# A change to a kernel

A Trainium2 kernel in raw Bass. Each change is traced through the code before it is run; then its result is given, and at the end why.

## The inputs

From the reference program:

~~~python
kernel_name = 'mk_audio_tower_d1_tok_audfeat256_r4_3b5fea'
~~~

The reference program's inputs, by name, type and shape:

~~~text
x: float32 [4, 750, 128]
L0_tok_kernel: float32 [3, 128, 64]
L0_tok_bias: float32 [64]
L0_tok_beta: float32 [64]
L0_tok_moving_mean: float32 [64]
L0_tok_moving_var: float32 [64]
L0_attn_Wqkv: float32 [64, 1536]
L0_attn_bqkv: float32 [1536]
L0_attn_W0: float32 [512, 64]
L0_attn_b0: float32 [64]
L0_ffn_w1s: float32 [255, 64]
L0_ffn_b1s: float32 [255]
L0_ffn_w2s: float32 [255, 64, 64]
L0_ffn_b2s: float32 [255, 64]
~~~

## The kernel

This version passes the check below. Parts that the changes do not touch are left out, as marked.

~~~python
from contextlib import ExitStack
import numpy as np
import concourse.bass as bass
from concourse import mybir
B, NIN, CIN = 4, 750, 128
TAPS, D = 3, 64
N = NIN - TAPS + 1
H = 8
NPAIR = H // 2
DEPTH = 8
NODES = 2 ** DEPTH - 1
LEAVES = 2 ** (DEPTH - 1)
P = 128
NT = -(-N // P)
START = [min(t * P, N - P) for t in range(NT)]
DUP = NT * P - N
CLASSES = (1, 2, 0)
CLASS_N = {0: 250, 1: 249, 2: 249}
CLASS_AT = {1: 0, 2: 249, 0: 498}
PSUM_AT = {1: 0, 2: 249, 0: 512}
PARTS = {1: (1, 2), 2: (0,)}
HALF = 125
KST = [CLASS_AT[c] + HALF * h for c in CLASSES for h in range(2)]
TOKEN0 = [3 * HALF * h + c for c in CLASSES for h in range(2)]
TT = B * NT
XP = 125
XB = NIN // XP
# ... lines 28 to 37 left out
G = 32
OVG = 96
STAT = LEAVES * G
SLOTS = STAT + OVG * G
ST_TILES, OV_TILES = STAT // P, OVG * G // P
F_TILES = ST_TILES + OV_TILES
C_ONE, C_H, C_ID = D, D + 1, 2 * D + 1
RW = C_ID + 1
# ... lines 46 to 54 left out
def tower(nc, x, k_tok, bias, beta, mean, var, Wqkv, bqkv, W0, b0, w1s, b1s, w2s, b2s, rows, hbuf, out):
    f32, f16, bf16, i32, u32 = (mybir.dt.float32, mybir.dt.float16, mybir.dt.bfloat16,
# ... lines 57 to 61 left out
    with ctx:
        def sb(name, shape, dt=f32):
            return ctx.enter_context(nc.sbuf_tensor(name, shape, dt))
        def sem(name):
            return ctx.enter_context(nc.semaphore(name))
        w7all = sb("w7", [P, (LEAVES + 1) * E1])
        w7 = w7all[:, 0:LEAVES * E1]
# ... lines 69 to 99 left out
        kk = sb("kk", [P, TAPS, D])
# ... lines 101 to 118 left out
        idh = sb("idh", [P, P], f16)
        tri = sb("tri", [P, P], bf16)
        tri_i = sb("tri_i", [P, P], bf16)
        ones = sb("ones", [P, P], bf16)
        sel = sb("sel", [P, 2])
        valid = sb("valid", [P, NT])
        nm = sb("nm", [P, 4, 2 * NT])
        sm = sb("sm", [P, 4, 2 * NT])
        at = sb("at", [P, 8, 2 * NT])
        ln1 = sb("ln1", [P, 2, 4, NT])
        ln2 = sb("ln2", [P, 4, NT])
        slot = sb("slot", [P, TT], i32)
        slf = sb("slf", [P, NT])
        beyond = sb("beyond", [P, NT, 3])
        leaf = sb("leaf", [P, 6])
        leaf16 = sb("leaf16", [P, 2, 6], f16)
        one16 = sb("one16", [P, 2], f16)
        ogi = sb("ogi", [P, 2], i32)
        (c_thr, c_jm, c_j32, c_last, c_new, c_cap, c_d0, c_d1, c_cnt, c_grp, c_on, c_dn, c_up, c_end, c_w, c_n1, c_a,
         c_mid, c_new0) = [slice(n, n + 1) for n in range(19)]
        col = sb("col", [P, 19])
        db = sb("db", [P, 2], bf16)
        pathb = sb("pathb", [P, LEAVES], bf16)
        pathr = sb("pathr", [P, LEAVES], bf16)
        pth = sb("pth", [P, 3, LEAVES])
        giota = sb("giota", [P, LEAVES])
        ind = sb("ind", [P, OVG], bf16)
        gw = sb("gw", [P, 4, DEPTH])
# ... lines 147 to 152 stand in the diff
        xs = va[:, 0:NX * 4 * RW].rearrange("p (r t c) -> p r t c", r=NX, t=4)
        z0 = NX * 4 * RW
        wy = va[:, z0:z0 + 2 * DEPTH * D].rearrange("p (r c) -> p r c", r=2)
        yv = va[:, z0 + 2 * DEPTH * D:z0 + 2 * DEPTH * D + 2 * DEPTH * E1].rearrange(
            "p (r h l o) -> p r h l o", r=2, h=2, o=E1)
        xsT = qk[:].rearrange("p j n -> p (j n)")[:, 0:3 * 512].rearrange("p (r c) -> p r c", r=3)
        NO = 12
        yo = pre[:, 0:NO * D].rearrange("p (r c) -> p r c", r=NO)
# ... lines 161 to 166 stand in the diff
        def banks(k):
            return k + 3 * max(0, k - ST_TILES)
        (s_par, s_w, s_bq, s_w0, s_w1, s_b1, s_tab, s_low, s_fill, s_id, s_segs) = [
            sem(n) for n in ("params_in", "wqkv_in", "bq_in", "w0_in", "w1_in",
                             "b1_in", "table_in", "low_table_in", "rows_filled", "consts_ready", "rows_written")]
        (s_sgn, s_xtp, s_xtc, s_cv, s_h, s_hn, s_sum, s_rs, s_xn, s_hi, s_xhl, s_xhp, s_xhT, s_wh, s_wq, s_bnb, s_kq,
         s_hb) = [sem(n) for n in (
            "signs", "x_blocks_T", "x_blocks_copied", "conv_done", "bn_scaled", "h_ready", "ln_sums", "ln_rstd", "ln_x",
            "x_hi", "x_lo", "xhat_T", "xhat_copied", "wq_hi", "wq_split", "bn_rows", "kq_ready", "h_plus_b0")]
        (s_full, s_fa, s_fd, s_score, s_exp, s_first, s_pf, s_max, s_qc, s_kc, s_lo, s_prod, s_mhi, s_ch, s_cl, s_cb) = [sem(n) for n in (
            "bank_filled", "bank_freed_by_act", "bank_freed_by_dve", "scores", "exps", "first_qk_out", "first_qk", "maxima", "qk_hi_q", "qk_hi_k", "qk_lo", "qk_prod",
            "vw0_hi", "bias_row_hi", "bias_row_lo", "bias_rows")]
        s_hw = [sem(f"h_rows_written{g}") for g in range(B)]
        s_hr = [sem(f"h_rows_in{b}") for b in range(B)]
        s_xin = [sem(f"x_in{b}") for b in range(B)]
        s_xsr = [sem(f"rows_in{r}") for r in range(NX)]
        s_outr = [sem(f"out_written{r}") for r in range(NO)]
        s_st = [sem(f"stacks_in{r}") for r in range(3)]
        (s_dd, s_ex, s_at, s_wyv, s_hy, s_h2, s_c2, s_ss2, s_xh2, s_mt, s_gelu) = [sem(n) for n in (
            "diag_shifted", "diag_exp", "at_ready", "av_weighted", "av_added", "h2_sums", "ln2_squares", "ln2_sumsq",
            "xhat2_ready", "leaf_of_token", "gelu_done")]
# ... lines 188 to 195 stand in the diff
            def link(ins):
                n[0] += 1
                ins.then_inc(s, 1)
                engine.wait_ge(s, n[0])
            return link
        NU = B * NPAIR
        AHEAD = 2
        LASTB = NU - NPAIR
        FIRST = [("xb", 2), ("xb", 3), ("cv", 1)]
        def fills(u, i):
            b, ph = u // NPAIR - 1, u % NPAIR
            f = []
            if 1 <= u <= NU and i < 3:
                f.append(("d", u - 1, i))
            if u + AHEAD < NU and 3 <= i <= 6:
                f.append(("q" if i < 5 else "k", u + AHEAD, 2 - i % 2))
            f += {(0, 2): [("wt", 0)], (0, 8): [("wm", 0)], (0, 10): [("wt", 1)], (1, 1): [("xh", 1)],
                  (1, 8): [("wm", 1)], (1, 10): [("wt", 2)], (1, 11): [("cv", 2)], (2, 8): [("wm", 2)], (2, 9): [("cb", 0)],
                  (2, 11): [("cv", 3)], (3, 8): [("xh", 2)], (3, 10): [("w1", 0)], (4, 6): [("xh", 3)]}.get((u, i), [])
            if 0 <= b < B - 1 and ph < 2 and i in (7, 9, 11):
                f.append(("yt", b, 3 * ph + (i - 7) // 2))
            if u == NU - 2:
                f += {4: [("yp", LASTB, 0)], 6: [("yp", LASTB, 1)], 8: [("yp", LASTB + 1, 0)],
                      10: [("yp", LASTB + 1, 1)]}.get(i, [])
            if u == NU - 1:
                f += {5: [("t", b, 0)], 6: [("t", b, 1)], 7: [("L", b, 0)], 8: [("L", b, 1)], 9: [("yp", u - 1, 0)],
                      10: [("A", b, 0)], 11: [("yp", u - 1, 1)]}.get(i, [])
# ... lines 223 to 272 left out
        def _(sp):
# ... lines 274 to 285 left out
            sp.dma_start(b0r[:], b0.partition_broadcast(P)).then_inc(s_b0, 16)
# ... lines 287 to 289 left out
            sp.dma_start(w1T[D:D + 1, 0:NODES], b1s.unsqueeze(0)).then_inc(s_b1, 16)
# ... lines 291 to 301 left out
            def h_in(b, groups):
# ... lines 303 to 305 left out
                for t in range(NT):
                    m = min(HALF, CLASS_N[CLASSES[t // 2]] - HALF * (t % 2))
                    r0 = b * N + TOKEN0[t]
                    sp.dma_start(xrow[0:m, b * NT + t, C_H:C_ID], hbuf[r0:r0 + 3 * m - 2:3, :]).then_inc(s_hr[b], 16)
            wv = w2s.rearrange("n d o -> d n o")
            for w in range(NU):
# ... lines 312 to 340 left out
                if w == 5:
                    sp.dma_start(rows.rearrange("(t p) c -> p t c", p=P),
                                 zrow[:].unsqueeze(1).to_broadcast([P, F_TILES, RW])).then_inc(s_fill, 16)
                if w == 7:
                    sp.dma_start(w7[0:D, :].rearrange("p (n o) -> p n o", o=E1)[:, :, 0:D],
                                 wv[:, LEAVES - 1:, :]).then_inc(s_tab, 16)
                    sp.wait_ge(s_z7, 1)
                    sp.dma_start(w7[D:D + 1, :].rearrange("p (n o) -> p n o", o=E1)[:, :, 0:D],
                                 b2s[LEAVES - 1:, :].unsqueeze(0)).then_inc(s_tab, 16)
            sp.wait_ge(s_score, 2 * NT * NU)
            tv = wlow.rearrange("p (e o) -> p e o", o=E1)[:, :, 0:D]
            bv = b2s.unsqueeze(0)
            for rows_, src in ((slice(0, D), wv), (slice(D, D + 1), bv)):
                if src is bv:
                    sp.wait_ge(s_zl, LOWZ)
# ... lines 356 to 364 left out
            def load_rows(k):
                if k >= NX:
                    for t in range(4 * (k - NX), 4 * (k - NX) + 4):
                        sp.wait_ge(s_outr[t % NO], 16 * (t // NO + 1))
                sp.dma_start(xs[:, k % NX], rv[:, 4 * k:4 * k + 4, :]).then_inc(s_xsr[k % NX], 16)
            for k in range(ST_TILES // 4):
                load_rows(k)
            sp.wait_ge(s_goff, 1)
            groups = sp.value_load(nact[0:1, 0:1], min_val=0, max_val=OVG)
            for k in range(ST_TILES // 4, F_TILES // 4):
                with sp.If(groups > 4 * (4 * k - ST_TILES)):
                    load_rows(k)
            for k in range(ST_TILES - NO, ST_TILES):
                sp.wait_ge(s_outr[k % NO], 16 * (k // NO + 1))
            for m in range(ST_TILES // 4, F_TILES // 4):
                with sp.If(groups > 4 * (4 * m - ST_TILES)):
                    for k in range(4 * m, 4 * m + 4):
                        sp.wait_ge(s_outr[k % NO], 16 * (k // NO + 1))
        @block.gpsimd
        def _(pool):
# ... lines 385 to 394 left out
            link(gp.tensor_scalar(bnp[:, 0:1], par[:, 3:4], BN_EPS, 1.0, ALU.add, ALU.mult))
            link(gp.tensor_tensor(bnp[:, 2:3], bnp[:, 0:1], half[0:D, 0:1], ALU.pow))
            link(gp.tensor_tensor(bnp[:, 1:2], par[:, 0:1], par[:, 2:3], ALU.subtract))
            link(gp.tensor_tensor(bnp[:, 1:2], bnp[:, 1:2], bnp[:, 2:3], ALU.mult))
            link(gp.tensor_tensor(bnp[:, 1:2], bnp[:, 1:2], par[:, 1:2], ALU.add))
            link(gp.tensor_scalar(bnp[:, 0:1], bnp[:, 2:3], 4.0, 0.0, ALU.mult, ALU.add))
            pool.sem_inc(s_bnp, 1)
# ... lines 402 to 428 left out
            link(gp.tensor_scalar(beyond[:, :, 2], valid[:], -float(BIG), float(BIG), ALU.mult, ALU.add))
            link(gp.memset(zrow[:, C_ID:C_ID + 1].bitcast(i32), BIG))
# ... lines 431 to 441 left out
            def h_bias(b):
                if b == 0:
                    pool.wait_ge(s_b0, 16)
                pool.wait_ge(s_hr[b], 16 * NT)
                hv = xrow[0:XP, b * NT:(b + 1) * NT, C_H:C_ID]
                gp.tensor_tensor(hv, hv, b0r[0:XP].unsqueeze(1).to_broadcast([XP, NT, D]), ALU.add).then_inc(s_hb, 1)
            def token_numbers():
                for t in range(TT):
                    b, j = divmod(t, NT)
                    gp.iota(xrow[:, t, C_ID:C_ID + 1].bitcast(i32), pattern=[[0, 1]], base=b * N + TOKEN0[j],
# ... lines 452 to 454 left out
                pool.sem_inc(s_z7, 1)
            def path_matrix():
                gp.iota(giota[:], pattern=[[1, LEAVES]], base=0, channel_multiplier=0,
# ... lines 458 to 461 left out
                link(gp.memset(col[:, c_w], float(LEAVES)))
                for lv in range(1, DEPTH):
                    link(gp.affine_select(out=col[:, c_w], in_=col[:, c_w], compare_op=ALU.is_ge,
                                          fill=float(LEAVES // 2 ** lv), base=2 ** lv - 2, pattern=[[0, 1]],
                                          channel_multiplier=-1))
                link(gp.tensor_tensor(col[:, c_a], col[:, c_n1], col[:, c_w], ALU.mult))
                link(gp.tensor_scalar(col[:, c_a], col[:, c_a], -float(LEAVES), 1.0, ALU.add, ALU.mult))
                link(gp.tensor_scalar(col[:, c_mid], col[:, c_w], 0.5, 0.0, ALU.mult, ALU.add))
                link(gp.tensor_tensor(col[:, c_mid], col[:, c_mid], col[:, c_a], ALU.add))
                link(gp.tensor_tensor(col[:, c_end], col[:, c_w], col[:, c_a], ALU.add))
                for n, (c, f) in enumerate(((c_a, -1.0), (c_mid, 2.0), (c_end, -1.0))):
                    link(gp.tensor_scalar(pth[:, n, :], giota[:], col[:, c], f, ALU.is_ge, ALU.mult))
                link(gp.tensor_tensor(pth[:, 0, :], pth[:, 0, :], pth[:, 1, :], ALU.add))
                link(gp.tensor_tensor(pth[:, 0, :], pth[:, 0, :], pth[:, 2, :], ALU.add))
                link(gp.affine_select(out=pathb[:], in_=pth[:, 0, :], compare_op=ALU.is_ge, fill=0.0, base=LEAVES - 2,
                                      pattern=[[0, LEAVES]], channel_multiplier=-1))
                link(gp.tensor_scalar(pathr[:], pathb[:], 0.5, 1.0, ALU.is_ge, ALU.mult))
# ... lines 479 to 481 left out
            def leaf_columns():
                pool.wait_ge(*freed["w1", 0])
                pool.wait_ge(s_b1, 16)
                link(gp.tensor_copy(w1_columns(w7, slice(0, LEAVES)), w1T[:, LEAVES - 1:NODES]))
                pool.sem_inc(s_wc, 1)
            def low_columns():
                for e0, lvs in LOW:
                    m, k = 2 ** lvs[-1], len(lvs)
                    for i, lv in enumerate(lvs):
                        n = 2 ** lv
                        last = gp.tensor_copy(
                            w1_columns(wlow, slice(e0 + i, e0 + m * k, k)).rearrange("p (n r) -> p n r", n=n),
                            w1T[:, n - 1:2 * n - 1].unsqueeze(2).to_broadcast([E1, n, m // n]))
                link(last)
# ... lines 496 to 506 left out
            def qk_prod(w):
# ... lines 508 to 511 left out
                gp.tensor_tensor(qk[:, w % 3, 0:N], q32[:, w % 2, 0:N], k32[:, w % 2, 0:N],
                                 ALU.mult).then_inc(s_prod, 1)
# ... lines 514 to 517 left out
            def add_heads(b, t):
# ... lines 519 to 522 left out
                hv = xrow[0:XP, k, C_H:C_ID]
# ... lines 524 to 527 left out
            def add_pair(w):
# ... lines 529 to 531 left out
                hv = xrow[0:XP, TT - NT:TT, C_H:C_ID]
# ... lines 533 to 536 left out
            def ln2_squares(b):
                pool.wait_ge(s_h2, b + 1)
                bt = slice(b * NT, (b + 1) * NT)
                link(gp.tensor_scalar(ln2[:, 2, :], ln2[:, 0, :], -1.0 / D, 0.0, ALU.mult, ALU.add))
                link(gp.tensor_tensor(cent[:, 0], xrow[:, bt, C_H:C_ID],
                                      ln2[:, 2, :].unsqueeze(2).to_broadcast([P, NT, D]), ALU.add))
                gp.tensor_tensor(sq[:], cent[:, 0], cent[:, 0], ALU.mult).then_inc(s_c2, 1)
            def ln2_rstd(b):
                pool.wait_ge(s_ss2, b + 1)
                link(gp.tensor_scalar(ln2[:, 2, :], ln2[:, 1, :], 1.0 / D, LN_EPS, ALU.mult, ALU.add))
                link(gp.tensor_tensor(ln2[:, 3, :], ln2[:, 2, :], half[:, 0:NT], ALU.pow))
            def ln2_x(b):
                bt = slice(b * NT, (b + 1) * NT)
                gp.tensor_tensor(xrow[:, bt, 0:D], cent[:, 0],
                                 ln2[:, 3, :].unsqueeze(2).to_broadcast([P, NT, D]), ALU.mult).then_inc(s_xh2, 1)
# ... lines 552 to 565 left out
            link(gp.memset(xrow[:, :, C_H:C_ID], 0.0))
# ... lines 567 to 584 left out
                if u == 3:
                    rstd1(3)
                    h_bias(0)
                    h_bias(1)
                if u == 4:
                    leaf_columns()
                if u == 7:
                    h_bias(2)
                    h_bias(3)
                if 0 <= b < B - 1 and ph < 2:
                    for t in range(3 * ph, 3 * ph + 3):
                        add_heads(b, t)
                if u == NU - 2:
                    add_pair(LASTB)
                if 0 <= b < B - 1 and ph == 2:
                    ln2_squares(b)
                if b >= 1 and ph == 3 and b < B - 1:
                    own_slots(b - 1)
                if NU - 2 <= u < NU:
                    add_pair(u - 1)
                if u == NU:
                    ln2_rstd(B - 1)
                    pool.sem_inc(s_rs2, 1)
            own_slots(B - 2)
            pool.wait_ge(s_zl, LOWZ)
            low_columns()
            own_slots(B - 1)
            outf = out.rearrange("b n o -> (b n) o")
# ... lines 613 to 618 stand in the diff
                                      bounds_check=T - 1, oob_is_err=False).then_inc(s_outr[k % NO], 16)
            for k in range(ST_TILES):
                rows_out(k)
            for m in range(ST_TILES // 4, F_TILES // 4):
                with pool.If(groups > 4 * (4 * m - ST_TILES)):
                    for k in range(4 * m, 4 * m + 4):
                        rows_out(k)
        @block.tensor
        def _(pe):
            mm = nc.tensor.matmul
            pe.wait_ge(s_id, 1)
            def take(f):
                if number[f] >= 2:
                    pe.wait_ge(*freed[order[number[f] - 2]])
                return zone(f)
            def x_blocks(b, z):
                pe.wait_ge(s_sgn, b + 1)
                xp = z[:, 0:384].bitcast(bf16).rearrange("p (j n) -> p j n", j=XB)
                for j in range(XB):
                    last = nc.tensor.transpose(xp[:, j, 0:XP], sgn[:, b * XB + j, :], idb[0:XP, 0:XP])
                return last
            def conv(g, z):
                pe.wait_ge(*(freed["xb", g] if g >= 2 else (s_xtc, 2)))
                if g == 0:
                    pe.wait_ge(s_kq, 1)
                for j, (xb, t) in enumerate(LN_GROUPS[g]):
                    for k in range(TAPS):
                        last = mm(z[:, j * D:(j + 1) * D], xT[:, xb, START[t] + k:START[t] + k + P], kq[:, k, :],
                                  start=(k == 0), stop=(k == TAPS - 1))
                return last
            def xhat_T(g, z):
                pe.wait_ge(s_xhl, g + 1)
                xp = z[:, 0:384].bitcast(f16)
                for j in range(NT):
                    last = nc.tensor.transpose(xp[:, j * P:(j + 1) * P], xhl[:, g % 2, j].rearrange("p a d -> p (a d)"),
                                               idh[:])
                return last
            pe.wait_ge(s_bnp, 1)
            for n in range(2):
                last = mm(Z[3][:, 512 + n * D:512 + (n + 1) * D], bnp[:, n:n + 1].to_broadcast([D, P]), idf[0:D, 0:D],
                          start=True, stop=True)
            last.then_inc(s_bnb, 1)
# ... lines 661 to 664 left out
            def project(kind, w, part, z):
# ... lines 666 to 668 left out
                for c in PARTS[part]:
                    r0, g = divmod(base + c, 3)
                    for a in range(2):
                        last = mm(z[:, PSUM_AT[c] % 512:PSUM_AT[c] % 512 + CLASS_N[c]],
                                  wq[:, a, g * H * D + j * P:g * H * D + (j + 1) * P],
                                  xhT[:, r0:r0 + CLASS_N[c]], start=(a == 0), stop=(a == 1))
                return last
            def diagonal(w, n):
# ... lines 677 to 680 left out
                for t in range(2 * n, 2 * n + 2):
                    last = mm(z[0:XP, t:t + NT + 1:NT], qk[:, w % 3, KST[t]:KST[t] + XP], sel[:],
                              start=True, stop=True)
                if n == 2:
                    last.then_inc(s_full, 1)
            def v_weights_T(g):
                z = take(("wt", g))
                for h in range(H):
                    last = nc.tensor.transpose(z[0:D, h * D:(h + 1) * D], wst[0:D, g * H * D + h:(g + 1) * H * D:H],
                                               idf[0:D, 0:D])
                last.then_inc(s_full, 1)
            def v_times_w0(g):
# ... lines 693 to 695 left out
                for h in range(H):
                    last = mm(z[:, h * D:(h + 1) * D], wvT[:, h].rearrange("p a c -> p (a c)"), w0n[:, h, :],
                              start=True, stop=True)
                last.then_inc(s_full, 1)
            def v_bias_w0():
                z = take(("cb", 0))
                pe.wait_ge(s_bq, 32)
                for h in range(H):
                    last = mm(z[0:3, h * D:(h + 1) * D], bqn[0:D, :, h], w0n[:, h, :], start=True, stop=True)
                last.then_inc(s_full, 1)
# ... lines 706 to 716 left out
            def pair_out(w, n):
# ... lines 718 to 720 left out
                for t in range(4 * n, min(4 * n + 4, NT)):
# ... lines 722 to 726 left out
                    last = mm(zt, pick[:, g, 0:XP], cb[:, js], start=False, stop=True)
                last.then_inc(s_full, 1)
# ... lines 729 to 734 left out
            def x2_T(b, n):
                z = take(("t", b, n))
                pe.wait_ge(s_xh2, b + 1)
                for t in range(3):
                    last = nc.tensor.transpose(z[0:E1, t * HALF:(t + 1) * HALF], xrow[0:XP, b * NT + 3 * n + t, 0:E1],
                                               idf[0:XP, 0:XP])
                last.then_inc(s_full, 1)
# ... lines 742 to 755 left out
            def group_prefix(b):
                z = take(("pf", b))
                pe.wait_ge(s_dg, b + 1)
                for n, m in enumerate((tri, tri_i, ones)):
                    mm(z[:, n:n + 1], m[:], db[:, 0:1], start=True, stop=False)
                    last = mm(z[:, n:n + 1], ones[:], db[:, 1:2], start=False, stop=True)
                last.then_inc(s_full, 1)
            def slots(b):
# ... lines 764 to 766 left out
                for t in range(NT):
# ... lines 768 to 770 left out
                    last = mm(zt[:, 0:2], Xt[:, ts], one16[:], start=False, stop=True)
                last.then_inc(s_full, 1)
            def scores(u, i):
# ... lines 774 to 782 left out
                for a in range(2):
                    for c0, c1 in ((0, 512), (512, N)):
                        last = mm(z[0:XP, c0:c1], kst[:, u % 3, a, hd, KST[t]:KST[t] + XP],
                                  qst[:, u % 3, hd, c0:c1], start=(a == 0), stop=(a == 1))
                last.then_inc(s_score, 1)
# ... lines 788 to 826 left out
            pe.wait_ge(s_bn, 1)
# ... lines 828 to 836 left out
            for f in FIRST:
                fill(f)
            for u in range(NU + NPAIR):
                for i in range(2 * NT):
                    if u < NU:
                        scores(u, i)
                    for f in fills(u, i):
                        fill(f)
            pe.wait_ge(*freed["sl", B - 1])
            mm(Z[3][0:32, 512:512 + OVG], ones[:, 0:32], ind[:], start=True, stop=True).then_inc(s_lam, 1)
            tv = wlow.rearrange("p (e o) -> p e o", o=E1)
            pe.wait_ge(s_tab, 16 * 2)
            pe.wait_ge(s_low, 16 * 2 * sum(2 ** (lvs[-1] - lv) for _, lvs in LOW for lv in lvs))
            pe.wait_ge(s_wc, 2)
            pe.wait_ge(s_zl, LOWZ + 1)
            def xs_T(m):
                pe.wait_ge(s_xsr[m % NX], 16 * (m // NX + 1))
                if m >= 2:
                    pe.wait_ge(s_xc, m - 1)
                for t in range(4):
                    last = nc.tensor.transpose(Z[0][0:D + 1, 512 * (m % 2) + t * P:512 * (m % 2) + (t + 1) * P],
                                               xs[:, m % NX, t, 0:D + 1], idf[:])
                last.then_inc(s_xp, 1)
            def tile_ready(k):
                if k % 4 == 0:
                    pe.wait_ge(s_xc, k // 4 + 1)
            def bank_ready(n):
                if n >= ST_TILES + NY:
# ... lines 865 to 870 stand in the diff
                y = y_bank(k)
                xk = xsT[:, k // 4 % 3, (k % 4) * P:(k % 4 + 1) * P]
                mm(y[:, 0], xk, tv[:, T03 + 4 * (k // 4):T03 + 4 * (k // 4) + 4, :], start=True, stop=True)
                mm(y[:, 1, 0:2], xk, tv[:, T45 + 2 * k:T45 + 2 * k + 2, :], start=True, stop=True)
                for g in range(2):
                    gs = slice(2 * G * g, 2 * G * (g + 1))
                    mm(y[gs, 1, 2], xk[:, gs], tv[:, T6 + 2 * k + g, :], start=True, stop=True)
                for g in range(4):
                    gs = slice(G * g, G * (g + 1))
                    last = mm(y[gs, 1, 3], xk[:, gs], w7[:, (4 * k + g) * E1:(4 * k + g + 1) * E1],
                              start=True, stop=True)
# ... lines 882 to 900 stand in the diff
                    mm(y[:, 0:4 * E1], xg, wlow[:, bass.ds(node(g, 4) * (4 * E1) + T03 * E1, 4 * E1)],
                       start=True, stop=True)
                    mm(y[:, 512:512 + 2 * E1], xg, wlow[:, bass.ds(node(g, 2) * (2 * E1) + T45 * E1, 2 * E1)],
                       start=True, stop=True)
                    mm(y[:, 512 + 2 * E1:512 + 3 * E1], xg, wlow[:, bass.ds(node(g, 1) * E1 + T6 * E1, E1)],
# ... lines 906 to 911 stand in the diff
            for k in range(ST_TILES):
                if k % 4 == 0 and k + 4 < ST_TILES:
                    xs_T(k // 4 + 1)
# ... lines 915 to 925 stand in the diff
            def x_copy(b, z):
                xp = z[:, 0:384].bitcast(bf16).rearrange("p (j n) -> p j n", j=XB)
                return sc_.copy(xT[:, b, :].rearrange("p (n j) -> p n j", j=XB),
                                xp[:, :, 0:XP].rearrange("p j n -> p n j"))
            act.dma_start(kk[:], k_tok.rearrange("t c o -> c t o")).then_inc(s_par, 16)
            for n, t in enumerate((bias, beta, mean, var)):
                act.dma_start(par[:, n:n + 1], t.unsqueeze(1)).then_inc(s_par, 16)
            def w_hi(g):
                if g == 0:
                    act.wait_ge(s_w, 32)
                gs = slice(g * H * D, (g + 1) * H * D)
                sc_.copy(wq[:, 0, gs].rearrange("p (h d) -> p h d", h=H),
                         wst[:, gs].rearrange("p (d h) -> p h d", h=H)).then_inc(s_wh, 1)
            def x_hi(b):
                act.wait_ge(s_xn, b + 1)
                if b >= 2:
                    act.wait_ge(*(full(("xh", b - 2)) if b > 2 else (s_xhp, 1)))
                sc_.copy(xhl[:, b % 2, :, 0, :], xn[:, b % 2]).then_inc(s_hi, 1)
            def xhat_copy(b, z):
                xp = z[:, 0:384].bitcast(f16)
                j = 0
                while j < NT:
                    xb, t = LN_GROUPS[b][j]
                    n = 1
                    while j + n < NT and LN_GROUPS[b][j + n] == (xb, t + n) and t + n < NT - 1:
                        n += 1
                    c0 = START[t]
                    c1 = min(c0 + n * P, START[-1]) if t < NT - 1 else N
                    last = sc_.copy(xhT[:, xb * N + c0:xb * N + c1], xp[:, j * P:j * P + c1 - c0])
                    j += n
                return last
            def qk_out(kind, w, part, z):
# ... lines 958 to 962 left out
                for c in PARTS[part]:
                    g = (base + c) % 3
                    bv = (bq8 if kind == "q" else bq)[:, g * NPAIR + j:g * NPAIR + j + 1]
                    last = sc_.activation(dst[:, CLASS_AT[c]:CLASS_AT[c] + CLASS_N[c]],
                                          z[:, PSUM_AT[c] % 512:PSUM_AT[c] % 512 + CLASS_N[c]], ACT.Identity, bias=bv,
                                          scale=D ** -0.5 if kind == "q" else 1.0)
                return last
# ... lines 970 to 973 left out
            def v_bias_rows():
                act.wait_ge(*full(("cb", 0)))
                sc_.copy(c32[:, 0, :], zone(("cb", 0))[0:3, 0:H * D]).then_inc(s_fa, 1)
                act.wait_ge(*freed["cb", 0])
                act.wait_ge(s_id, 2)
                sc_.copy(cb[0:3, :], c32[:, 0, :]).then_inc(s_ch, 1)
            def v_bias_low():
                act.wait_ge(s_cl, 1)
                sc_.copy(cb[32:35, :], c32[:, 1, :]).then_inc(s_cb, 1)
            def take(f):
# ... lines 984 to 995 left out
                elif kind == "wt":
                    if f[1]:
                        act.wait_ge(*full(("wm", f[1] - 1)))
                    sc_.copy(wvT, z[0:D, 0:H * D].rearrange("p (h c) -> p h c", h=H).unsqueeze(2).to_broadcast(
                        [D, H, 2, D])).then_inc(s_fa, 1)
                elif kind == "w1":
                    act.wait_ge(s_id, 2)
                    sc_.mul(w1T[0:D, NODES:256], idf[0:D, 0:1], 0.0)
                    sc_.copy(w1T[0:D, 0:NODES], z[0:D, 0:NODES]).then_inc(s_fa, 1)
                else:
# ... lines 1006 to 1008 left out
                    sc_.copy(xT2[:, TH * n:TH * n + TH], z[0:E1, 0:TH]).then_inc(s_fa, 1)
            def exps(u, i):
# ... lines 1011 to 1015 left out
                sc_.activation(z, z, ACT.Exp, bias=nm[0:XP, u % 4, i:i + 1],
                               accum_out=sm[0:XP, u % 4, i:i + 1]).then_inc(s_exp, 1)
            def diag_exp(w):
                act.wait_ge(s_dd, w + 1)
                av = at[0:XP, w % 8]
                sc_.activation(av, av, ACT.Exp).then_inc(s_ex, 1)
            def table_zeros():
                act.wait_ge(s_score, 2 * NT * NU)
                m = LOWN * E1 // LOWZ
                for n in range(LOWZ):
                    sc_.copy(wlow[D:P, n * m:(n + 1) * m], zrow[D:P, 0:1].to_broadcast([D, m])).then_inc(s_zl, 1)
                sc_.copy(xsT[D:P].rearrange("p r c -> p (r c)"), zrow[D:P, 0:1].to_broadcast([D, 1536])).then_inc(s_zl, 1)
            def vw0_hi(g):
                act.wait_ge(*full(("wm", g)))
                sc_.copy(mw[:, 0, g * H * D:(g + 1) * H * D], zone(("wm", g))[:, 0:H * D]).then_inc(s_mhi, 1)
            act.wait_ge(s_bnb, 1)
            sc_.copy(bn[:].rearrange("p a d -> p (a d)"), Z[3][:, 512:512 + 2 * D]).then_inc(s_bn, 1)
# ... lines 1033 to 1043 left out
            act.wait_ge(s_bq8, 1)
# ... lines 1045 to 1049 left out
            take(("xb", 3))
            for u in range(NU + NPAIR):
                for i in range(2 * NT):
                    if u < NU:
                        exps(u, i)
                    for f in act_takes(u, i):
                        take(f)
                    if u < 3 and i == 8:
                        vw0_hi(u)
                    if (u, i - 1) in NORMED:
                        x_hi(NORMED[u, i - 1])
                    if (u, i) == (3, 3):
                        v_bias_low()
                    if 1 <= u <= NU and i == 4:
                        diag_exp(u - 1)
                    if (u, i) == (NU, 4):
                        table_zeros()
            act.wait_ge(s_zl, LOWZ + 1)
            sc_.activation(warm[:], half[0:1, 0:1], ACT.Gelu)
            def xs_copy(m):
                act.wait_ge(s_xp, m + 1)
                if m >= 3:
                    act.wait_ge(s_y, banks(4 * (m - 2)))
                sc_.copy(xsT[0:D + 1, m % 3, :], Z[0][0:D + 1, 512 * (m % 2):512 * (m % 2) + 512]).then_inc(s_xc, 1)
            def gates(k, y):
                if k >= 4:
                    act.wait_ge(s_wy, k - 3)
                w = gw[:, k % 4].rearrange("p (h l) -> p h l", h=2)
# ... lines 1078 to 1089 stand in the diff
                with act.If(groups > 4 * (4 * m - ST_TILES)):
                    xs_copy(m)
                    for k in range(4 * m, 4 * m + 4):
                        if k >= ST_TILES + 2:
                            act.wait_ge(s_wy, k - 1)
                        for g in range(4):
                            act.wait_ge(s_y, banks(k) + g + 1)
                            sc_.copy(yv[g * G:(g + 1) * G, k % 2], y_bank(banks(k) + g)[0:G]).then_inc(s_yv, 1)
                        act.wait_ge(s_yv, 4 * (k - ST_TILES + 1))
                        gates(k, yv[:, k % 2])
        @block.vector
        def _(dve):
            v = nc.vector
            link = chain(dve, vs)
            def signs(b):
                dve.wait_ge(s_xin[b], 16)
                v.tensor_scalar(sgn[:, b * XB:(b + 1) * XB, :], xin[:, b * XB:(b + 1) * XB, :], 0.0, 0.5,
                                ALU.is_ge, ALU.subtract).then_inc(s_sgn, 1)
            signs(0)
            dve.wait_ge(s_par, 16 * 5)
            v.tensor_scalar(kq[:], kk[:], 0.0, 0.5, ALU.is_ge, ALU.subtract).then_inc(s_kq, 1)
            signs(1)
            def center(b, n, z):
                hv = hn[:, b]
                c, l = cent[:, b % 2], ln1[:, b % 2]
                if n == 0:
                    dve.wait_ge(*(full(("cv", b)) if b else (s_cv, 1)))
                    if b == 0:
                        dve.wait_ge(s_bn, 1)
                    cv = z[:, 0:NT * D].rearrange("p (t d) -> p t d", t=NT)
                    done = freed["cv", b] if b else (s_h, 1)
                    v.tensor_tensor(hv, cv, bn[:, 0:1, :].to_broadcast([P, NT, D]), ALU.mult).then_inc(done[0], 1)
                    dve.wait_ge(*done)
                elif n == 1:
                    v.tensor_tensor(hv, hv, bn[:, 1:2, :].to_broadcast([P, NT, D]), ALU.add).then_inc(s_hn, 1)
                    dve.wait_ge(s_hn, b + 1)
                elif n == 2:
                    link(v.tensor_reduce(l[:, 0, :], hv, X, ALU.add))
                    link(v.tensor_scalar(l[:, 0, :], l[:, 0, :], -1.0 / D, None, ALU.mult))
                elif n == 3:
                    link(v.tensor_tensor(c, hv, l[:, 0, :].unsqueeze(2).to_broadcast([P, NT, D]), ALU.add))
                elif n == 4:
                    link(v.tensor_tensor(sq[:], c, c, ALU.mult))
                else:
                    link(v.tensor_reduce(l[:, 1, :], sq[:], X, ALU.add))
                    v.tensor_scalar(l[:, 2, :], l[:, 1, :], 1.0 / D, LN_EPS, ALU.mult, ALU.add).then_inc(s_sum, 1)
# ... lines 1136 to 1144 left out
            def normalise(b):
# ... lines 1146 to 1149 left out
                v.tensor_tensor(xn[:, b % 2], cent[:, b % 2], l[:, 3, :].unsqueeze(2).to_broadcast([P, NT, D]),
                                ALU.mult).then_inc(s_xn, 1)
# ... lines 1152 to 1165 left out
            v.tensor_scalar(bq8[:], bq[:], D ** -0.5, None, ALU.mult).then_inc(s_bq8, 1)
# ... lines 1167 to 1186 left out
            def diag_weights(w):
# ... lines 1188 to 1190 left out
                v.tensor_tensor(at[0:XP, w % 8], at[0:XP, w % 8], sm[0:XP, w % 4], ALU.mult).then_inc(s_at, 1)
            def weigh_heads(b, t):
# ... lines 1193 to 1198 left out
                av = at[0:XP, w0:w0 + NPAIR, :].rearrange("p j (a t) -> p t j a", a=2)[:, t].unsqueeze(3).to_broadcast(
                    [XP, NPAIR, 2, D])
                v.tensor_tensor(prod[0:XP, k % 4].rearrange("p (j a o) -> p j a o", j=NPAIR, a=2),
                                zone(("yt", b, t))[0:XP].rearrange("p (j a o) -> p j a o", j=NPAIR, a=2),
                                av, ALU.mult).then_inc(s_wyv, 1)
                dve.wait_ge(s_wyv, k + 1)
                dve.sem_inc(s_fd, 1)
            def weigh_pair(w, n):
# ... lines 1207 to 1213 left out
                av = at[0:XP, w % 8].rearrange("p (a t) -> p t a", a=2)[:, ts].unsqueeze(3).to_broadcast([XP, m, 2, D])
                v.tensor_tensor(pair_prod[0:XP, w % 2, ts],
                                zone(("yp", w, n))[0:XP, 0:m * P].rearrange("p (t a o) -> p t a o", t=m, a=2),
                                av, ALU.mult).then_inc(s_wyv, 1)
                dve.wait_ge(s_wyv, k + 1)
                dve.sem_inc(s_fd, 1)
            def last_heads(w):
                hv = xrow[0:XP, TT - NT:TT, C_H:C_ID]
# ... lines 1222 to 1247 left out
            def leaf_ranks(b):
# ... lines 1249 to 1253 left out
                link(v.tensor_tensor_scan(Ct, ones[:, 0:1].to_broadcast([P, NIN]), mT, zrow[:, 0:1], ALU.mult, ALU.add))
            def leaf_counts(b):
                link(v.tensor_tensor(col[:, c_new0], col[:, c_cnt], Ct[:, NIN - 1:NIN], ALU.add))
                link(v.tensor_scalar(ogi[:, 0:1], col[:, c_new0], -1.0, float(G - 1), ALU.add, ALU.max))
# ... lines 1258 to 1263 left out
            def rank_of_token(b):
                v.tensor_tensor(Xt, Ct, mT, ALU.mult).then_inc(s_xt, 1)
                v.tensor_scalar(col[:, c_cap], col[:, c_grp], float(G), float(G + 1), ALU.mult, ALU.add)
                v.tensor_tensor(leaf[:, 1:2], col[:, c_jm], col[:, c_cnt], ALU.add)
                link(v.tensor_scalar(leaf[:, 2:3], col[:, c_cnt], -1.0, float(G + 1), ALU.mult, ALU.add))
# ... lines 1269 to 1271 left out
            def group_slots(b):
                dve.wait_ge(*full(("pf", b)))
                z = zone(("pf", b))
                link(v.tensor_scalar(col[:, c_new], z[:, 0:1], float(G), float(STAT + 1), ALU.mult, ALU.add))
# ... lines 1276 to 1279 left out
                v.scalar_tensor_tensor(ind[:], giota[:, 0:OVG], col[:, c_end], ind[:], ALU.is_ge, ALU.add)
# ... lines 1281 to 1288 left out
                link(v.tensor_scalar(col[:, c_up], col[:, c_dn], 0.0, leaf[:, 5:6], ALU.is_gt, ALU.mult))
                link(v.tensor_tensor(col[:, c_last], col[:, c_last], col[:, c_up], ALU.add))
            def slots(b):
# ... lines 1292 to 1296 left out
                link(v.tensor_tensor(e, slf[0:XP].unsqueeze(2).to_broadcast([XP, NT, 2]), z[:, :, 2:4], ALU.is_ge))
                link(v.tensor_tensor(e, e, z[:, :, 4:6], ALU.mult))
# ... lines 1299 to 1324 left out
            def ln2_sums(b):
                dve.wait_ge(s_hy, NT * (b + 1) if b < B - 1 else NT * b + NPAIR)
                bt = slice(b * NT, (b + 1) * NT)
                v.tensor_reduce(ln2[:, 0, :], xrow[:, bt, C_H:C_ID], X, ALU.add).then_inc(s_h2, 1)
# ... lines 1329 to 1331 left out
            def ln2_last():
                bt = slice((B - 1) * NT, TT)
                dve.wait_ge(s_h2, B)
                link(v.tensor_scalar(ln2[:, 2, :], ln2[:, 0, :], -1.0 / D, None, ALU.mult))
                link(v.tensor_tensor(cent[:, 0], xrow[:, bt, C_H:C_ID],
                                     ln2[:, 2, :].unsqueeze(2).to_broadcast([P, NT, D]), ALU.add))
                link(v.tensor_tensor(sq[:], cent[:, 0], cent[:, 0], ALU.mult))
                v.tensor_reduce(ln2[:, 1, :], sq[:], X, ALU.add).then_inc(s_ss2, 1)
            def ln2_last_x():
                bt = slice((B - 1) * NT, TT)
                dve.wait_ge(s_rs2, 1)
                v.tensor_tensor(xrow[:, bt, 0:D], cent[:, 0],
                                ln2[:, 3, :].unsqueeze(2).to_broadcast([P, NT, D]), ALU.mult).then_inc(s_xh2, 1)
# ... lines 1345 to 1361 left out
                        diag_weights(u - 1)
                    if 0 <= b < B - 1 and (ph, i) == (2, 9):
                        ln2_sums(b)
                    if 0 <= b < B - 1 and (ph, i) == (3, 1):
                        ln2_sumsq(b)
                    if 1 <= b < B - 1 and (ph, i) == (1, 1):
                        leaf_ranks(b - 1)
                    if 1 <= b < B - 1 and (ph, i) == (1, 3):
                        leaf_counts(b - 1)
                    if 1 <= b < B - 1 and (ph, i) == (1, 5):
                        rank_of_token(b - 1)
                    if (u, i) == (NU, 3):
                        leaf_ranks(B - 2)
                    if (u, i) == (NU, 4):
                        leaf_counts(B - 2)
                    if u == NU and i == 8:
                        last_heads(NU - 1)
                        ln2_sums(B - 1)
                        ln2_last()
                        rank_of_token(B - 2)
                    if u == NU and i == 9:
                        ln2_last_x()
                    if u == NU + 1 and i == 8:
                        leaf_ranks(B - 1)
                        leaf_counts(B - 1)
                        rank_of_token(B - 1)
            dve.wait_ge(s_lam, 1)
            lz = Z[3][0:1, 512:512 + OVG]
# ... lines 1390 to 1419 stand in the diff
                with dve.If(groups > 4 * (4 * m - ST_TILES)):
# ... lines 1421 to 1427 stand in the diff
def kernel(**inputs):
    import concourse.bacc as _bacc
    from concourse import mybir as _mybir
    from concourse.bass_utils import run_bass_kernel_spmd as _run
    nc = _bacc.Bacc("TRN2", target_bir_lowering=False, num_devices=1)
    arrays, args = {}, []
    for name in _INS:
        a = np.ascontiguousarray(inputs[name])
        arrays[f"in_{name}"] = a
        args.append(nc.dram_tensor(f"in_{name}", a.shape, _mybir.dt.from_np(a.dtype), kind="ExternalInput").ap())
    rows = nc.dram_tensor("sorted_rows", (SLOTS, RW), _mybir.dt.float32).ap()
    hbuf = nc.dram_tensor("h_rows", (B * N, D), _mybir.dt.float32).ap()
    out = nc.dram_tensor("out_0", (B, N, D), _mybir.dt.float32, kind="ExternalOutput").ap()
    tower(nc, *args, rows, hbuf, out)
    r = _run(nc, [arrays], core_ids=[0])
    return r.results[0]["out_0"]
~~~

## The check

Each version is built for the chip and then run in the instruction-level simulator with its race detector on. The run must end, and the outputs must be finite and agree with the reference within bounds. A version can fail by a data race, a semaphore race, a deadlock, NaN or inf, wrong values, a read of memory that it has not written, or a refusal by the build. The simulator fills memory that was never written with NaN and refuses most reads of bytes that still belong to an earlier tile. The race detector takes semaphore waits and drains, with what follows from them, as order. Queue order serves between TensorE's matmuls and transposes, except in the row-tile case below; on another engine it does not order a compute instruction's write after an earlier compute instruction's read, whatever the distance. It also counts as data races, when nothing orders them, two engines on one PSUM bank and 32-partition quadrant, reads included; two matmuls from different row tiles of one tiling mode into one bank and quadrant; and two Pool instructions in which different Q7 cores both read or both write the same 16 partitions, the cores being counted from each operand's start partition. A wait on an engine's compute instruction covers its earlier compute instructions. Most reads of SBUF or PSUM bytes last written under another tensor's name are refused, padding included.

## Change 1, to the kernel above

~~~diff
--- before.py
+++ after.py
@@ -147,6 +147,7 @@
         warm = sb("warm", [1, 1])
         lamf = sb("lamf", [1, OVG])
         lami = sb("lami", [1, OVG // 2], i32)
+        lam4 = sb("lam4", [1, OVG // 4], i32)
         lamq = sb("lamq", [1, OVG], i32)
         nact = sb("nact", [1, 1], i32)
         NX = 6
@@ -161,6 +162,7 @@
         Z = [ctx.enter_context(nc.psum_tensor(f"Z{i}", [P, 1024], f32)) for i in range(4)]
         E = [Z[3][:, 0:512], Z[3][:, 512:1024]]
         NY = 3
+        AW = 4
         def y_bank(n):
             return Z[1 + n % NY][:].rearrange("p (h c) -> p h c", h=2)[:, :, 0:4 * E1].rearrange(
                 "p h (l o) -> p h l o", o=E1)
@@ -188,8 +190,8 @@
         (s_path, s_thr, s_dg, s_vn, s_xt, s_lam, s_goff, s_slot, s_rs2, s_wc) = [sem(n) for n in (
             "path_matrix", "path_thresholds", "new_groups", "group_slots", "slot_terms", "group_leaf", "group_offsets",
             "slots", "ln2_rstd", "w1_columns")]
-        (s_b0, s_bnp, s_bn, s_bq8, s_z7, s_zl, s_abs, s_xp, s_xc, s_y, s_yv, s_wy, s_sl, s_yo) = [sem(n) for n in (
-            "b0_in", "bn_by_feature", "bn_ready", "q_bias_ready", "w7_zeros", "low_zeros", "gate_abs", "xs_T", "xsT_copied", "y_ready", "y_moved", "weighted", "levels_summed", "rows_out")]
+        (s_b0, s_bnp, s_bn, s_bq8, s_z7, s_zl, s_abs, s_xp, s_xc, s_y, s_yv, s_wa, s_wy, s_sl, s_yo) = [sem(n) for n in (
+            "b0_in", "bn_by_feature", "bn_ready", "q_bias_ready", "w7_zeros", "low_zeros", "gate_abs", "xs_T", "xsT_copied", "y_ready", "y_moved", "weighted_by_act", "weighted", "levels_summed", "rows_out")]
         vs, ps_, as_ = sem("vector_step"), sem("pool_step"), sem("scalar_step")
         def chain(engine, s):
             n = [0]
@@ -613,6 +615,9 @@
             pool.wait_ge(s_goff, 1)
             groups = pool.value_load(nact[0:1, 0:1], min_val=0, max_val=OVG)
             def rows_out(k):
+                pool.wait_ge(s_sl, k + 1)
+                o = yo[:, k % NO, :]
+                gp.tensor_tensor(o, o, xs[:, (k // 4) % NX, k % 4, C_H:C_ID], ALU.add).then_inc(s_yo, 1)
                 pool.wait_ge(s_yo, k + 1)
                 ids = xs[:, (k // 4) % NX, k % 4, C_ID:C_ID + 1]
                 gp.indirect_dma_start(outf, bass.IndirectOffsetOnAxis(ids.bitcast(u32), 0), yo[:, k % NO, :], None,
@@ -865,6 +870,7 @@
                     pe.wait_ge(s_yv, n - NY - ST_TILES + 1)
                 elif n >= NY:
                     pe.wait_ge(s_wy, n - NY + 1)
+                    pe.wait_ge(s_wa, n - NY + 1)
             def tile_products(k):
                 tile_ready(k)
                 bank_ready(k)
@@ -882,19 +888,14 @@
                 last.then_inc(s_y, 1)
             def load_leaves(k):
                 kk = k - ST_TILES
-                return [nc.tensor.value_load(lami[0:1, 2 * kk + i:2 * kk + i + 1], min_val=0,
-                                             max_val=LEAVES * LEAVES - 1) for i in range(2)]
-            def overflow_products(k, pairs):
+                return nc.tensor.value_load(lam4[0:1, kk:kk + 1], min_val=0, max_val=LEAVES ** 4 - 1)
+            def overflow_products(k, leaves):
                 following = None
                 def node(g, sh):
-                    if g % 2:
-                        return pairs[g // 2] >> (7 + sh)
-                    return (pairs[g // 2] >> sh) & (LEAVES - 1 >> sh)
+                    return (leaves >> (7 * g + sh)) & (LEAVES - 1 >> sh)
                 tile_ready(k)
                 xk = xsT[:, k // 4 % 3, (k % 4) * P:(k % 4 + 1) * P]
                 for g in range(4):
-                    if g == 2 and k % 4 < 3:
-                        following = load_leaves(k + 1)
                     bank_ready(banks(k) + g)
                     y = Z[1 + (banks(k) + g) % NY][0:G, :]
                     xg = xk[:, G * g:G * (g + 1)]
@@ -906,6 +907,8 @@
                        start=True, stop=True)
                     mm(y[:, 512 + 3 * E1:512 + 4 * E1], xg, w7all[:, bass.ds(node(g, 0) * E1, E1)],
                        start=True, stop=True).then_inc(s_y, 1)
+                    if g == 0 and k % 4 < 3:
+                        following = load_leaves(k + 1)
                 return following
             pe.wait_ge(s_goff, 1)
             xs_T(0)
@@ -915,11 +918,11 @@
                 tile_products(k)
             groups = pe.value_load(nact[0:1, 0:1], min_val=0, max_val=OVG)
             for m in range(ST_TILES // 4, F_TILES // 4):
+                leaves = load_leaves(4 * m)
                 with pe.If(groups > 4 * (4 * m - ST_TILES)):
                     xs_T(m)
-                    pairs = load_leaves(4 * m)
                     for k in range(4 * m, 4 * m + 4):
-                        pairs = overflow_products(k, pairs)
+                        leaves = overflow_products(k, leaves)
         @block.scalar
         def _(act):
             sc_ = nc.scalar
@@ -1078,12 +1081,22 @@
                 sc_.activation(w, y[:, :, :, D], ACT.Abs).then_inc(s_abs, 1)
                 act.wait_ge(s_abs, k + 1)
                 sc_.activation(w, w, ACT.Gelu).then_inc(s_gelu, 1)
+            def weigh_first(k):
+                act.wait_ge(s_gelu, k + 1)
+                if k >= 2:
+                    act.wait_ge(s_sl, k - 1)
+                y = y_bank(k)
+                for n in range(AW):
+                    last = sc_.activation(wy[:, k % 2, n * D:(n + 1) * D], y[:, 0, n, 0:D], ACT.Copy,
+                                          scale=gw[:, k % 4, n:n + 1])
+                last.then_inc(s_wa, 1)
             xs_copy(0)
             for k in range(ST_TILES):
                 if k % 4 == 0 and k + 4 < ST_TILES:
                     xs_copy(k // 4 + 1)
                 act.wait_ge(s_y, k + 1)
                 gates(k, y_bank(k))
+                weigh_first(k)
             act.wait_ge(s_goff, 1)
             groups = act.value_load(nact[0:1, 0:1], min_val=0, max_val=OVG)
             for m in range(ST_TILES // 4, F_TILES // 4):
@@ -1390,30 +1403,29 @@
             link(v.tensor_copy(lamq[:], lz))
             link(v.tensor_scalar(lamq[:], lamq[:], LEAVES - 1, None, ALU.bitwise_and))
             link(v.tensor_copy(lamf[:], lamq[:]))
-            v.scalar_tensor_tensor(lami[:], lamf[:, 1::2], float(LEAVES), lamf[:, 0::2], ALU.mult,
-                                   ALU.add).then_inc(s_goff, 1)
+            link(v.scalar_tensor_tensor(lami[:], lamf[:, 1::2], float(LEAVES), lamf[:, 0::2], ALU.mult, ALU.add))
+            link(v.tensor_scalar(lam4[:], lami[:, 1::2], 14, None, ALU.logical_shift_left))
+            v.tensor_tensor(lam4[:], lam4[:], lami[:, 0::2], ALU.bitwise_or).then_inc(s_goff, 1)
             def weigh(k):
                 dve.wait_ge(s_gelu, k + 1)
-                y = y_bank(k) if k < ST_TILES else yv[:, k % 2]
-                v.tensor_tensor(wy[:, k % 2].rearrange("p (h l o) -> p h l o", h=2, o=D), y[:, :, :, 0:D],
-                                gw[:, k % 4].rearrange("p (h l) -> p h l", h=2).unsqueeze(3).to_broadcast([P, 2, 4, D]),
-                                ALU.mult).then_inc(s_wy, 1)
+                w = wy[:, k % 2].rearrange("p (h l o) -> p h l o", h=2, o=D)
+                gv = gw[:, k % 4].rearrange("p (h l) -> p h l", h=2).unsqueeze(3).to_broadcast([P, 2, 4, D])
+                if k >= ST_TILES:
+                    v.tensor_tensor(w, yv[:, k % 2, :, :, 0:D], gv, ALU.mult).then_inc(s_wy, 1)
+                    return
+                y = y_bank(k)
+                v.tensor_tensor(w[:, 1], y[:, 1, :, 0:D], gv[:, 1], ALU.mult).then_inc(s_wy, 1)
             def sum_levels(k):
                 if k >= NO:
                     dve.wait_ge(s_outr[k % NO], 16 * (k // NO))
                 dve.wait_ge(s_wy, k + 1)
+                if k < ST_TILES:
+                    dve.wait_ge(s_wa, k + 1)
                 v.tensor_reduce(yo[:, k % NO, :], wy[:, k % 2].rearrange("p (l o) -> p o l", o=D), X,
                                 ALU.add).then_inc(s_sl, 1)
-            def add_residual(k):
-                dve.wait_ge(s_sl, k + 1)
-                o = yo[:, k % NO, :]
-                v.tensor_tensor(o, o, xs[:, (k // 4) % NX, k % 4, C_H:C_ID], ALU.add).then_inc(s_yo, 1)
             for k in range(ST_TILES):
                 weigh(k)
-                if k >= 1:
-                    add_residual(k - 1)
                 sum_levels(k)
-            add_residual(ST_TILES - 1)
             dve.wait_ge(s_goff, 1)
             groups = dve.value_load(nact[0:1, 0:1], min_val=0, max_val=OVG)
             for m in range(ST_TILES // 4, F_TILES // 4):
@@ -1421,7 +1433,6 @@
                     for k in range(4 * m, 4 * m + 4):
                         weigh(k)
                         sum_levels(k)
-                        add_residual(k)
 _INS = ["x", "L0_tok_kernel", "L0_tok_bias", "L0_tok_beta", "L0_tok_moving_mean", "L0_tok_moving_var",
         "L0_attn_Wqkv", "L0_attn_bqkv", "L0_attn_W0", "L0_attn_b0", "L0_ffn_w1s", "L0_ffn_b1s",
         "L0_ffn_w2s", "L0_ffn_b2s"]
~~~

### Trace

**Step 1. The hunks in order.**
- `lam4` is a new SBUF tensor `[1, OVG // 4]` i32, which is 24 words.
- `AW = 4` is a Python constant.
- A semaphore `s_wa` ("weighted_by_act") is added.
- `rows_out(k)`: Pool adds the `xs` residual into `yo[:, k % NO]`, waits on `s_sl` and increments `s_yo`.
- `bank_ready`: PE also waits on `s_wa`.
- `load_leaves`/`overflow_products`: one register holds four 7-bit leaves. The load for a block moves ahead of `pe.If`, and the next load moves behind g == 0.
- `weigh_first(k)`: ACT writes columns 0..255 of `wy[:, k % 2]` from bank 0 of `y_bank(k)`.
- DVE packs `lam4`. `weigh` covers half 1 only for k < 32, `sum_levels` also waits on `s_wa`, and `add_residual` is gone.

**Step 2. Packing of `lam4`.** LEAVES is 128, so `lamq` is masked to 0..127 by `bitwise_and`. `lami` = odd·128 + even, at most 16383, exact in fp32. `lami[:, 1::2]` has 24 elements, as has `lam4`. The shift by 14 gives at most 16383·2^14, below 2^28. The Trainium skill's page on DVE scalar operands says shifts and OR are exact on the 32-bit lane in raw-bit mode, and that an immediate is then a raw pattern. The OR brings in `lami[:, 0::2]`, so group g sits at bits 7g. Each of the three steps is separated by `link`, which waits on its own increment. `s_goff` now rides on the OR, after every earlier DVE instruction, so `nact` and `lam4` are both covered by it, provided `nact` is written earlier on DVE; its write is among lines left out.

**Step 3. PE's use of it.** ST_TILES = 128·32/128 = 32, OV_TILES = 24, F_TILES = 56, and m runs 8..13. `load_leaves(4 * m)` reads kk = 0, 4, ..., 20; inside, k % 4 < 3 loads kk+1, so the largest is 23, which is in range. `pe.wait_ge(s_goff, 1)` stands before all of them. Could a load ahead of an untaken `If` read unwritten words? All 96 columns of `lz` come from the matmul on `ind[:]`, so all 24 words exist and are below `max_val`. `node(g, sh)` = `(leaves >> (7 * g + sh)) & (127 >> sh)`: g = 3, sh = 4 would shift 25 and leave three bits. For sh = 4 the old code gave pair bits 7+4 up, the same three bits. At k % 4 == 3 `following` is None, but the next m reloads `leaves`. The indices agree with the old ones.

**Step 4. `weigh_first` operands.** `y[:, 0, n, 0:D]` is `[P, 64]` fp32 in PSUM, the output is `[P, 64]` in SBUF, and the scale is a `[P, 1]` SBUF slice of `gw`. The ScalarE page allows scale as a per-partition pointer and says copy sits in every table set, so Gelu's set stays active. Level n of half 0 uses `gw[..., n]` and lands at `n * D`, matching the `(h l o)` layout of `wy`. The four instructions write disjoint columns, and only the last increments `s_wa`, which covers the first three.

**Step 5. PSUM banks.** `Z[i]` is 1024 fp32, two banks. ACT's `weigh_first(k)` reads bank 0 of the pair, DVE's `weigh(k)` reads `y[:, 1]`, bank 1. ACT's Abs reads both banks; can it meet DVE? DVE waits `s_gelu >= k+1`, whose Gelu follows the wait on `s_abs`. ACT then goes on to Abs on `y_bank(k+1)`, another Z. PE refills at n = k+3: it waits `s_wy >= k+1` and `s_wa >= k+1`, so both readers are done. At n = 34 both thresholds are 32, the last values `s_wa` and the tile phase of `s_wy` reach. From n = 35 the first branch uses `s_yv` as before. No bank has two engines at once.

**Step 6. Reuse of `wy[:, k % 2]`.** Readers are `sum_levels(k-2)`. ACT waits `s_sl >= k-1` for k >= 2: at k = 2, one sum, that of tile 0. At k = 31, thirty sums, tile 29 included. That closes ACT's half.

DVE's half is the suspicious one: the removed `add_residual(k-2)` used to wait `s_sl >= k-1` before `weigh(k)`, and queue order on DVE does not order a write after an earlier read. In the new stream, for k = 2: weigh(0), sum(0), weigh(1), sum(1), weigh(2). `sum_levels(1)` waits `s_wy >= 2`, met by weigh(1), and that instruction is later than sum(0) on the same engine. A wait on an engine's compute instruction covers its earlier compute instructions, so sum(0) is finished before weigh(2). The same holds at k = 17 through `s_wy >= 17`, and at k = 31. The order survives.

At k = 32 DVE writes both halves of slot 0: ACT's writes of tile 30 are covered by sum(30)'s `s_wa >= 31`, sum(30) itself by sum(31)'s wait `s_wy >= 32`. Slot 1 at k = 33 follows likewise.

**Step 7. Reuse of `gw[:, k % 4]`.** ACT now reads it too. `gates(4)` writes slot 0, read by `weigh_first(0)`. `weigh_first(1)` waits `s_gelu >= 2`, met by a Gelu issued after `weigh_first(0)`, so the read is complete. For `gates(35)` against `weigh_first(31)`, the wait on `s_abs` inside `gates(32)` covers it. DVE's read is covered by `s_wy >= k-3`.

**Step 8. First write of `wy` by ACT.** `wy` lies in `va`. Before tile 0, ACT waits `s_y >= 1`, a matmul behind PE's attention reads and behind PE's wait on `s_goff`, hence behind DVE's earlier work. The row loads that PE waits for follow Pool's scatters. The name is still `va`. The first use of `va` itself is in lines left out.

**Step 9. Pool's residual.** `rows_out(k)` waits `s_sl >= k+1`, so `yo` is complete. The `xs` slot has landed: s_sl follows s_wy, s_gelu, s_y, s_xc, s_xp and PE's wait on `s_xsr`. Both operands and the output are SBUF, fp32, 128 partitions from 0, so each Q7 core stays on its own sixteen. The scatter waits `s_yo >= k+1`, now incremented only by Pool, so its data is finished.

At k = 12 DVE rewrites `yo[:, 0]`: it waits `s_outr[0] >= 16`, a DMA behind Pool's add. `load_rows(6)` overwrites `xs[:, 0]` after `s_outr` for tiles 0..3, each behind its add. For k >= 32 the same chains run, and skipped blocks form a tail on all engines because the condition only tightens with m.

**Step 10. Progress.** ACT at tile k needs sum(k-2), which needs `s_wa >= k-1`, already issued by ACT. sum(k-2) for k-2 >= 12 needs the scatter of tile k-14, which Pool does after its sum. PE at tile k needs `s_wa` of tile k-3, behind `weigh_first(k-3)`. `xs_copy(6)` at k = 20 needs tiles 0..3 out, long since weighed. No circle closes.

**Step 11. Weighing.** Nothing found fails. The riskiest access is `weigh(k)` overwriting the half of `wy` that `sum_levels(k-2)` read, once `add_residual`'s wait is gone; `dve.wait_ge(s_wy, k + 1)` in the preceding `sum_levels` closes it. Residual doubt sits with the builder's view of Copy with a pointer scale and of a 28-bit register bound, where the Trainium skill does not say, and with unseen SBUF room. The forecast is that the version will pass.

Verdict before the run: it passes the check (chance of passing: 86 in 100).

### Result

The version passed the check. It also gave the right result on a Trainium2 chip.

## Why change 1 passed

A near version failed with a data race:

~~~text
PsumBankConflict: PSUM bank conflict (core 0): Activation READ(Z1) and the earlier DVE READ(Z1) both use PSUM bank 2, partitions 0-31, and nothing orders them: the earlier instruction is DVE instruction #490 and engine Activation is only synchronized with DVE instructions through #489.
Prior Instruction I-11422 : DVE TensorTensor wait:S[gelu_done]>=1 out=[dt.float32@va_set+3248:[[6016, 128], [1, 128]]] in=[dt.float32@Z1_set+130:[[1024, 128], [65, 2], [1, 64]], dt.float32@gw_set+2:[[32, 128], [1, 2], [0, 64]]] op=AluOpType.mult 
[cut]
~~~

From that version to this one:

~~~diff
--- before.py
+++ after.py
@@ -163,5 +163,5 @@
         E = [Z[3][:, 0:512], Z[3][:, 512:1024]]
         NY = 3
-        AW = 2
+        AW = 4
         def y_bank(n):
             return Z[1 + n % NY][:].rearrange("p (h c) -> p h c", h=2)[:, :, 0:4 * E1].rearrange(
@@ -1415,5 +1415,4 @@
                     return
                 y = y_bank(k)
-                v.tensor_tensor(w[:, 0, AW:4], y[:, 0, AW:4, 0:D], gv[:, 0, AW:4], ALU.mult)
                 v.tensor_tensor(w[:, 1], y[:, 1, :, 0:D], gv[:, 1], ALU.mult).then_inc(s_wy, 1)
             def sum_levels(k):
~~~

The easiest place to break is the split of `y_bank(k)` between two engines. Once `s_gelu` reaches k+1, ACT's `weigh_first(k)` and DVE's `weigh(k)` are both released, and nothing orders one against the other. `Z[1]` is 1024 fp32, so two banks: half 0 in bank 2, half 1 in bank 3. ACT reads `y[:, 0, n, 0:D]` for n = 0..3; DVE reads `y[:, 1, :, 0:D]`. With `AW = 4` the engine boundary falls on the bank boundary.

The near version had `AW = 2` and kept `y[:, 0, AW:4, 0:D]` on DVE. The message shows that read: offset 130 = 2·65, two levels 65 apart, waiting only on `gelu_done` >= 1. It met an Activation read of Z1 in bank 2, likely `weigh_first(0)` on levels 0 and 1; the Activation instruction is cut. The levels are disjoint, but the bank and partitions 0-31 are shared.

The rule is in the check and the PSUM page: two engines may not be on one bank and quadrant unordered, reads included. The page measured ScalarE read against VectorE read raising the collision on trn2.

Refilling is closed by `pe.wait_ge(s_wy, n - NY + 1)` with `pe.wait_ge(s_wa, n - NY + 1)`. In the earlier kernel DVE alone weighed both halves, after ACT's Abs.

The trace in hindsight. The forecast was right. Step 5 decided it: ACT on bank 0 of the pair, DVE on bank 1, both released by `s_gelu`. Step 11 ranked the reuse of `wy` as the riskiest access; that risk is closed as step 6 says, since `sum_levels(k-1)` waits for `s_wy` of `weigh(k-1)`, which is issued after `sum_levels(k-2)`. The run settles its doubts: the builder takes Copy with a pointer scale and the 28-bit register bound, and the SBUF room suffices; the chip run also gave the right result. The write of `nact` (step 2) and the first use of `va` (step 8) rested on left-out lines.

To carry over. When work on one PSUM tile is split by columns between ScalarE and VectorE after a common semaphore and nothing orders the two, check that the split falls on a 2 KiB bank boundary; disjoint columns of one bank and quadrant still collide, reads included.
